# A change to a kernel

A Trainium2 kernel in raw Bass. Each change is traced through the code before it is run; then its result is given, and at the end why.

## The inputs

From the reference program:

~~~python
kernel_name = 'mk_seq_preln_d1_jaxref_r4_22fa54'
~~~

The reference program's inputs, by name, type and shape:

~~~text
L0_attn_hidden_states: float32 [8, 512, 256]
L0_attn_Wq: float32 [256, 256]
L0_attn_Wk: float32 [256, 256]
L0_attn_Wv: float32 [256, 256]
L0_attn_Wo: float32 [256, 256]
L0_attn_rel_emb: float32 [32, 16]
L0_ffn_gate_w: float32 [7, 256]
L0_ffn_expert_bias: float32 [7]
L0_ffn_sw1: float32 [256, 256]
L0_ffn_sb1: float32 [256]
L0_ffn_sw2: float32 [256, 256]
L0_ffn_sb2: float32 [256]
L0_ffn_rw1: float32 [7, 256, 256]
L0_ffn_rb1: float32 [7, 256]
L0_ffn_rw2: float32 [7, 256, 256]
L0_ffn_rb2: float32 [7, 256]
~~~

## The kernel

This version passes the check below. Parts that the changes do not touch are left out, as marked.

~~~python
from contextlib import ExitStack
import concourse.bass as bass
from concourse import mybir
F32 = mybir.dt.float32
F32R = mybir.dt.float32r
BF16 = mybir.dt.bfloat16
U32 = mybir.dt.uint32
ALU = mybir.AluOpType
ACT = mybir.ActivationFunctionType
P = 128
B, S, D = 8, 512, 256
H, DH = 16, 16
TT = S // P
MC = D // P
HG, HPG = 4, 4
NI = HG * B
QUADS = NI // 4
SCALE = DH ** -0.5
NB = 32
FAR = 91
NE = 8
NR = 7
HID = 256
EPS = 1e-5
BIG = 3.0e38
# ... lines 26 to 38 stand in the diff
    return S - 1 - (FAR - 1) - (P - 1) - P * kt
def band(kt):
    return max(0, band_start(kt)), min(S, band_start(kt) + BW)
DW = B // 2 * H * S // P
def den_rows(t, stride, width, late, lead=0):
    return bass.AP(t.tensor, lead + late * (B // 2 * H * stride), [[stride, B // 2 * H], [width, S // width], [1, width]])
def raw(t):
    return t.bitcast(F32)
def wait_apart(engine, passed, sem, value):
    engine.wait_ge(sem, value)
    if not isinstance(value, int):
        engine.sem_inc(passed, 1)
def layer_kernel(nc, x, wqT, wkT, wvT, woT, rel_emb, gateT, expert_bias, w1, b1, w2, b2, low_rows,
# ... lines 52 to 56 left out
    q_dram = dram("q_parts", (B, HG, HPG, DH, 2, S), F32)
    k_dram = dram("k_parts", (B, HG, HPG, DH, 2, S), F32)
    v_dram = dram("v_rows", (B, HG, P, TT * HPG * DH), F32)
    ctx_dram = dram("ctx", (B, HG, P, S), F32)
    bias_dram = dram("bias_by_distance", (H, VLEN), F32)
    bias_parts_dram = dram("bias_parts_by_distance", (2, H, VLEN), F32)
    rden_dram = dram("inverse_denominators", (B, H, S), F32)
    far_dram = dram("bias_far", (H, KF, S), F32)
    top = ExitStack()
    with top:
        def mk(ctx):
            return (lambda n, s, d: ctx.enter_context(nc.sbuf_tensor(n, s, d)),
                    lambda n, s, d: ctx.enter_context(nc.psum_tensor(n, s, d)),
# ... lines 70 to 76 stand in the diff
        x1 = sb("x1", [P, 2, TT, D], F32)
        wo_f = sb("wo_f", [P, MC, D], F32)
        ga_f = sb("ga_f", [P, MC, NR], F32)
        eb = sb("eb", [NR, 1], F32)
# ... lines 81 to 87 left out
        cn_ld, rden_out = sem("cn_ld"), [sem("rden_out0"), sem("rden_out1")]
        c_out = [sem("ctx_out0"), sem("ctx_out1")]
        wst_ld = [sem(f"wst_ld{k}") for k in range(WS)]
        x_ld = [sem("x_ld0"), sem("x_ld1")]
        small_ld = sem("small_ld")
# ... lines 93 to 106 stand in the diff
            qk_out = [sem(f"qk_out{m}") for m in range(4)]
            v_out = sem("v_out")
            loads = attention_loads(locals())
            project(nc, mk, locals())
# ... lines 111 to 146 stand in the diff
        nonlocal count
        ins.then_inc(chain, 1)
        count = count + 1
        wait_apart(pool, passed, chain, count)
    link(pool.tensor_scalar(tmp[:, 0, :], var, EPS, None, ALU.add))
    link(pool.tensor_tensor(rstd, tmp[:, 0, :], half, ALU.pow))
    link(pool.tensor_tensor(tmp[:, 1, :], rstd, rstd, ALU.mult))
    link(pool.tensor_tensor(tmp[:, 1, :], tmp[:, 1, :], tmp[:, 0, :], ALU.mult))
    link(pool.tensor_scalar(tmp[:, 1, :], tmp[:, 1, :], -0.5, 1.5, ALU.mult, ALU.add))
    return count, pool.tensor_tensor(rstd, rstd, tmp[:, 1, :], ALU.mult)
def project(nc, mk, g):
    ident = g["ident"]
    x_t, q_dram, k_dram, v_dram = g["x_t"], g["q_dram"], g["k_dram"], g["v_dram"]
    passed, loads, k_st = g["passed"], g["loads"], g["k_st"]
    with ExitStack() as ctx:
        sb, ps, sem = mk(ctx)
        qk = sb("qk", [P, 4, 2, S], F32R)
        vs = sb("vs", [P, HG, TT, HPG * DH], F32)
        w_f, xt = g["wst"][:, 0:3], g["x1"]
        hot = g["near"][0:NB].rearrange("p j w -> p (j w)")[:, 0:VLEN + TT * S]
# ... lines 167 to 169 left out
        half = sb("half", [P, TT], F32)
# ... lines 171 to 178 left out
        w_loaded, w_hi, w_lo = sem("w_loaded"), sem("w_hi"), sem("w_lo")
        x_loaded = [sem("x_loaded0"), sem("x_loaded1")]
        half_set = sem("half_set")
        st_done, var_done, chain, rstd_done = (sem(n) for n in ("st_done", "var_done", "chain1", "rstd_done"))
        xh_done, xT_mm, hiT, loT = (sem(n) for n in ("xh_done", "xT_mm", "xT_hi", "xT_lo"))
        qk_mm, qk_hi, qk_lo, v_mm, v_done = (sem(n) for n in ("qk_mm", "qk_hi", "qk_lo", "v_mm", "v_copied"))
        rel = sb("rel", [NB, 2 * H], F32)
        bias_sb = sb("bias_sb", [64, S], F32)
        parts_sb = sb("parts_sb", [64, 2, S], F32R)
        far_sb = sb("far_sb", [P, 2, S], F32R)
        rows_f = sb("rows_f", [KM + KF, S], F32)
        rows_r = sb("rows_r", [KM + KF, S], F32R)
        pB = ps("pB", [P, 2, S], F32)
# ... lines 192 to 197 stand in the diff
            def _(sp):
                sp.dma_start(xt[:, 0], x_t[0]).then_inc(x_loaded[0], 16)
                for n, w in enumerate((g["wqT"], g["wkT"], g["wvT"])):
                    sp.dma_start(w_f[:, n], w.rearrange("(c p) f -> p c f", p=P)).then_inc(w_loaded, 16)
                sp.dma_start(xt[:, 1], x_t[1]).then_inc(x_loaded[1], 16)
                def slot(b, par, i, load):
# ... lines 204 to 206 left out
                    for m in range(4):
                        wait_apart(sp, passed, qk_lo, 4 * b + m + 1)
                        dst = (q_dram, k_dram)[m // 2]
                        hg = 2 * (m % 2)
                        sp.dma_start(dst[b, hg:hg + 2].rearrange("g h d a s -> (g h d) a s"),
                                     raw(qk[:, m])).then_inc(qk_out[m], 16)
# ... lines 213 to 219 stand in the diff
                    sp.dma_start(g["bias_parts_dram"].rearrange("a h v -> h a v")[:, :, S * c:S * c + S],
                                 raw(parts_sb[rows])).then_inc(bias_stored, 16)
                for kt in range(TT):
# ... lines 223 to 230 stand in the diff
                slot(1, 1, 0, True)
                with sp.Fori(1, B // 2 - 1) as i:
                    for par in range(2):
# ... lines 234 to 238 left out
                loads["step"](sp, 0, 0)
                slot(B - 1, 1, 3, False)
                for j in range(NEAR_FIRST, HPG):
                    loads["near"](sp, 0, j)
            @block.gpsimd
# ... lines 244 to 249 stand in the diff
                                   base=0, pattern=[[-1, P]], channel_multiplier=1).then_inc(id_done, 1)
                wait_apart(pool, passed, half_set, 1)
                def slot(b, par):
                    wait_apart(pool, passed, var_done, 4 * b + 4)
                    _, last = rsqrt_steps(pool, passed, mv[:, par], half[:], rstd[:, par], rtmp, chain, 5 * b)
                    last.then_inc(rstd_done, 1)
# ... lines 256 to 259 left out
            def _(dve):
# ... lines 261 to 264 left out
                def bias():
                    dve.wait_ge(bias_hi, 1)
                    dve.tensor_copy(bias_sb[:], pB[0:64, 0]).then_inc(bias_done, 1)
                    dve.tensor_tensor(parts_sb[:, 1], pB[0:64, 0], parts_sb[:, 0], ALU.subtract).then_inc(bias_done, 1)
                    dve.wait_ge(bias_hi, 2)
                    dve.tensor_tensor(far_sb[:, 1], pB[:, 1], far_sb[:, 0], ALU.subtract).then_inc(bias_done, 1)
# ... lines 271 to 277 stand in the diff
                    if not (isinstance(b, int) and b == 0):
                        dve.wait_ge(var_done, 4 * b)
                    for t in range(TT):
# ... lines 281 to 284 left out
                def normalise(b, par, first):
# ... lines 286 to 288 left out
                    for t in range(TT):
                        ins = dve.tensor_scalar(xh[:, t], xt[:, par, t], mv[:, par, t, 0:1], rstd[:, par, t:t + 1],
                                                ALU.subtract, ALU.mult)
                        ins.then_inc(xh_done, 1)
# ... lines 293 to 321 left out
            def _(act):
# ... lines 323 to 342 left out
                act.dma_start(rel[:, 0:H], g["rel_emb"]).then_inc(rel_loaded, 16)
                act.dma_start(hot[:, 0:VLEN], g["by_distance"]).then_inc(hot_loaded, 16)
                act.dma_start(hot[:, VLEN:], g["far_table"]).then_inc(hot_loaded, 16)
# ... lines 346 to 361 left out
            def _(pe):
                def turn(b, par, first=False):
# ... lines 364 to 366 left out
                    for c in range(MC):
                        for t in range(TT):
                            ins = pe.transpose(pT[:, c, P * t:P * t + P], xh[:, t, P * c:P * c + P], ident[:])
                        ins.then_inc(xT_mm, 1)
                def slot(b, par, one, first=False):
                    pe.wait_ge(loT, 2 * b + 2)
                    for m in range(4):
# ... lines 374 to 376 left out
                        for k, (c, (a, z)) in enumerate((c, hl) for c in range(MC) for hl in HL):
                            ins = pe.matmul(pQ[:, m % 2], w_p[:, a, w, c, P * h:P * h + P], xT[:, par, z, c],
                                            start=k == 0, stop=k == 5)
                        ins.then_inc(qk_mm, 1)
                    if one:
                        turn(b + 1, 1 - par)
                    for t2 in range(2):
                        if not first:
                            pe.wait_ge(v_done, 2 * b + t2 - 1)
                        for u in range(2):
                            t = 2 * t2 + u
                            for k, (c, (a, z)) in enumerate((c, hl) for c in range(MC) for hl in HL):
                                ins = pe.matmul(pV[:, t2, u], xT[:, par, a, c, P * t:P * t + P], w_p[:, z, 2, c],
                                                start=k == 0, stop=k == 5)
                        ins.then_inc(v_mm, 1)
# ... lines 392 to 395 left out
                for kt in range(TT):
                    ins = pe.matmul(pB[32 * kt:32 * kt + 32, 1], rel[:], hot[:, VLEN + S * kt:VLEN + S * kt + S],
                                    start=True, stop=True)
                ins.then_inc(bias_mm, 1)
# ... lines 400 to 412 left out
def load_context(sp, g, b):
    cn, rb, cn_ld, ctx_dram, rden_dram = g["cn"], g["rb"], g["cn_ld"], g["ctx_dram"], g["rden_dram"]
    for c in range(MC):
        rows = ctx_dram[b, 2 * c:2 * c + 2].rearrange("g (h two r) s -> two (g h) r s", two=2, r=DH)
        sp.dma_start(cn[:, c], rows[0]).then_inc(cn_ld, 16)
# ... lines 418 to 428 stand in the diff
        prob = sb("prob", [P, 2, HPG * TT, S], F32)
        v_aug = sb("v_aug", [P, 2, TT, HPG, 32], F32)
        sums = sb("sums", [P, 4, S], BF16)
        nmax = sb("nmax", [P, 2, TT, 2], F32)
        nparts = sb("nparts", [P, 2, TT, 2, KM], BF16)
        nrest = sb("nrest", [P, 2, TT, 2], F32)
        mrow = sb("mrow", [2 * KM, 2, S], F32R)
        den_ld, den_inv = sem("den_loaded"), sem("den_inverted")
        pS = ps("pS", [P, 3, S], F32)
        pE = ps("pE", [P, 4, S], F32)
        pC = ps("pC", [P, S], F32)
# ... lines 440 to 454 stand in the diff
            wait_apart(engine, passed, g["v_out"], 16 * B)
        with nc.Block() as block:
            @block.sync
            def _(sp):
                for j in range(HPG):
                    if j == 1:
# ... lines 461 to 467 stand in the diff
                    sp.dma_start(ctx_dram[4 * (quad % 2) + r, quad // 2], ctx_sb[:, par]).then_inc(c_out[par], 16)
                def slot(s, u, quad, first=False, load=True, tables=False):
                    if not (first and u < 2):
                        wait_apart(sp, passed, evac, s - 1)
# ... lines 472 to 487 stand in the diff
                    slot(u, u, 0, first=True)
                with sp.Fori(0, HG - 1) as i:
                    for k in (1, 2):
# ... lines 491 to 502 left out
                for u in range(4):
                    slot(NI - 4 + u, u, QUADS - 1, load=False)
                    if u == 1:
                        for par in range(2):
                            wait_apart(sp, passed, c_out[par], 16 * (NI // 2 - 2))
                        sp.dma_start(den[:], den_rows(ctx_dram, 2 * DH * S, DW, 0, DH * S)).then_inc(den_ld, 16)
# ... lines 509 to 513 left out
                for n in (NI - 2, NI - 1):
                    wait_apart(sp, passed, evac, n + 1)
                    store_ctx(QUADS - 1, n % 4, n % 2)
            @block.gpsimd
            def _(pool):
                for par in range(2):
                    pool.memset(v_aug[:, par].rearrange("p a b c -> p (a b c)"), 1.0).then_inc(ones_set, 1)
                pool.sem_inc(split_done, SPLIT0)
                wait_apart(pool, passed, ones_set, 2)
                def split(m, pair):
                    wait_apart(pool, passed, max_done, MAX0 + 16 * m + 8 * pair + 8)
                    wait_apart(pool, passed, turned, TURNED0 + 2 * m + pair - 1)
                    out = nparts[:, pair]
                    c = 3 * (2 * m + pair)
                    pool.tensor_copy(out[:, :, :, 0], nmax[:, pair]).then_inc(nchain, 1)
                    wait_apart(pool, passed, nchain, c + 1)
                    pool.tensor_tensor(nrest[:, pair], nmax[:, pair], out[:, :, :, 0], ALU.subtract).then_inc(nchain, 1)
                    wait_apart(pool, passed, nchain, c + 2)
                    pool.tensor_copy(out[:, :, :, 1], nrest[:, pair]).then_inc(nchain, 1)
                    wait_apart(pool, passed, nchain, c + 3)
                    pool.tensor_tensor(out[:, :, :, 2], nrest[:, pair], out[:, :, :, 1], ALU.subtract).then_inc(split_done, 1)
                with pool.Fori(0, QUADS) as i:
                    for u in range(4):
# ... lines 537 to 539 left out
                        wait_apart(pool, passed, v_ld[u], 16 * (i + 1))
                        wait_apart(pool, passed, pv_done, PV0 + 4 * m - 4)
                        pool.tensor_copy(v_aug[:, u % 2, :, :, 0:DH],
                                         v_raw[:, u].rearrange("p (t h e) -> p t h e", t=TT, h=HPG)).then_inc(v_ready, 1)
# ... lines 544 to 580 stand in the diff
                    for u in range(4):
                        slot(4 * i + u, u, i)
                for u in range(4):
                    slot(NI - 4 + u, u, QUADS - 1, last=True)
# ... lines 585 to 588 left out
            def _(act):
                def copy_max(m, pair, first=False):
                    act.wait_ge(turned, TURNED0 + 2 * m + pair + 1)
                    if not first:
                        act.wait_ge(m_ld[pair], 32 * m)
# ... lines 594 to 622 stand in the diff
                        act.wait_ge(c_out[par], 16 * stores)
                    act.activation(ctx_sb[:, par], pC[:, ORDER[0]], ACT.Copy).then_inc(evac, 1)
                copy_max(0, 0, True)
                send_max(0, 0, 0)
# ... lines 627 to 632 left out
                for u in range(4):
                    slot(NI - 4 + u, u, QUADS - 1, last=True)
                copy_ctx(NI - 2, 0, NI // 2 - 1)
                copy_ctx(NI - 1, 1, NI // 2 - 1)
            @block.tensor
# ... lines 638 to 657 stand in the diff
                    pe.wait_ge(split_done, SPLIT0 + 2 * m + pair + 1)
                    if scored is not None:
                        await_bank(scored, 15, HELD[f"pair {pair}"])
                    for t in range(TT):
                        ins = pe.matmul(pS[0:2 * KM, BANK[f"pair {pair}"], P * t:P * t + P],
# ... lines 663 to 711 stand in the diff
                with pe.Fori(1, QUADS - 1) as i:
                    for u in range(4):
                        slot(4 * i + u, u, i)
                for u in range(4):
                    slot(NI - 4 + u, u, QUADS - 1, last=True)
                for t in range(TT):
                    values(NI - 1, 1, t)
def finish(nc, mk, g):
    passed, ident = g["passed"], g["ident"]
# ... lines 721 to 725 left out
    with ExitStack() as ctx:
        sb, ps, sem = mk(ctx)
# ... lines 728 to 735 left out
        half = sb("half2", [P, TT], F32)
# ... lines 737 to 744 left out
        at = sb("at", [P, TT, 2], F32)
# ... lines 746 to 762 left out
        s = {n: sem(n) for n in names}
        st = [sem("out_st0"), sem("out_st1")]
# ... lines 765 to 775 left out
        with nc.Block() as block:
            @block.sync
            def _(sp):
                for par in range(2):
                    wait_apart(sp, passed, g["c_out"][par], 16 * NI // 2)
                sp.dma_start(den[:], den_rows(ctx_dram, 2 * DH * S, DW, 1, DH * S)).then_inc(s["den_ld"], 16)
# ... lines 782 to 793 left out
                def batch(b, par, i, first, last):
                    if not (isinstance(b, int) and b >= B - 2):
# ... lines 796 to 799 left out
                    if not (isinstance(b, int) and b >= B - 2):
# ... lines 801 to 806 left out
            def _(pool):
                pool.memset(half[:], -0.5).then_inc(s["half_set2"], 1)
                pool.memset(lgT[:], -BIG).then_inc(s["lg_set"], 1)
# ... lines 810 to 812 left out
                def inverse_deviation(b):
                    wait_apart(pool, passed, s["var2"], 4 * b + 4)
                    _, ins = rsqrt_steps(pool, passed, mv, half[:], rstd[:], rtmp, s["chain2"], 5 * b)
                    ins.then_inc(s["rstd2d"], 1)
# ... lines 817 to 820 left out
            def _(dve):
# ... lines 822 to 832 left out
                def residual(b, par, i):
                    dve.wait_ge(x_ld[par], 16 * (i + 1))
                    for t2 in range(2):
                        dve.wait_ge(s["wo_mm"], 2 * b + t2 + 1)
                        dve.tensor_tensor(x1[:, par, 2 * t2:2 * t2 + 2], pX[:, t2].rearrange("p (u d) -> p u d", u=2),
                                          x1[:, par, 2 * t2:2 * t2 + 2], ALU.add).then_inc(s["x1_add"], 1)
# ... lines 839 to 853 left out
                def gate(b):
                    dve.wait_ge(s["g_mm"], b + 1)
                    dve.tensor_scalar(lgT[0:NR], pX[0:NR, 0], eb[:, 0:1], None, ALU.add).then_inc(s["g_copied"], 1)
                def choose(b, par):
                    count = CH * b
                    def link(ins):
                        nonlocal count
                        ins.then_inc(s["chosen"], 1)
                        count = count + 1
                        wait_apart(dve, passed, s["chosen"], count)
                    def spread(t):
                        return t.unsqueeze(2).to_broadcast([P, TT, NE])
                    numbers = number[:].unsqueeze(1).to_broadcast([P, TT, NE])
# ... lines 867 to 913 left out
                def add(b, par, e, first):
                    n = NE * b + e
                    for t in range(TT):
                        if t % 2 == 0:
                            dve.wait_ge(s["d_mm"], 2 * n + t // 2 + 1)
                        row = x1[:, par, t]
# ... lines 920 to 1003 left out
            def _(pe):
                def mix(b, par, stage):
                    again = not (isinstance(b, int) and b == 0)
                    if stage == 2:
# ... lines 1008 to 1010 left out
                        for t2 in range(2):
                            for u in range(2):
                                t = 2 * t2 + u
                                for k, (c, (a, z)) in enumerate((c, hl) for c in range(MC) for hl in HL):
                                    ins = pe.matmul(pX[:, t2, D * u:D * u + D], cT[:, a, c, P * t:P * t + P], wo_p[:, z, c],
                                                    start=k == 0, stop=k == 5)
                            ins.then_inc(s["wo_mm"], 1)
                    if stage == 5:
# ... lines 1019 to 1021 left out
                        for c in range(MC):
                            for t in range(TT):
                                ins = pe.transpose(pX[:, c, P * t:P * t + P], xh[:, t, P * c:P * c + P], ident[:])
                            ins.then_inc(s["xT2_mm"], 1)
                    if stage == 6:
                        pe.wait_ge(s["xT2_lo"], 2 * b + 2)
                        for k, (c, (a, z)) in enumerate((c, hl) for c in range(MC) for hl in HL):
                            ins = pe.matmul(pX[0:NR, 0], ga_p[:, a, c], x2T[:, par, c, z], start=k == 0, stop=k == 5)
                        ins.then_inc(s["g_mm"], 1)
                    if stage == 7:
                        wait_apart(pe, passed, s["g_copied"], b + 1)
                        for t in range(TT):
                            ins = pe.transpose(pX[:, 1, NE * t:NE * t + NE], lgT[:, P * t:P * t + P], ident[0:NE, 0:NE])
# ... lines 1035 to 1092 left out
        far = 8 + (np.log(f / np.float32(8)) / np.float32(math.log(16)) * np.float32(8)).astype(np.int32)
# ... lines 1094 to 1101 left out
    near = hot(bucket(np.where(used, d, 0)), used)
# ... lines 1103 to 1108 left out
    rows = np.zeros((KM + KF, S), np.float32)
# ... lines 1110 to 1119 left out
    near, far, rows = bucket_tables()
# ... lines 1121 to 1141 left out
~~~

## The check

Each version is built for the chip and then run in the instruction-level simulator with its race detector on. The run must end, and the outputs must be finite and agree with the reference within bounds. A version can fail by a data race, a semaphore race, a deadlock, NaN or inf, wrong values, a read of memory that it has not written, or a refusal by the build. The simulator fills memory that was never written with NaN and refuses most reads of bytes that still belong to an earlier tile. The race detector takes semaphore waits and drains, with what follows from them, as order. Queue order serves between TensorE's matmuls and transposes, except in the row-tile case below; on another engine it does not order a compute instruction's write after an earlier compute instruction's read, whatever the distance. It also counts as data races, when nothing orders them, two engines on one PSUM bank and 32-partition quadrant, reads included; two matmuls from different row tiles of one tiling mode into one bank and quadrant; and two Pool instructions in which different Q7 cores both read or both write the same 16 partitions, the cores being counted from each operand's start partition. A wait on an engine's compute instruction covers its earlier compute instructions. Most reads of SBUF or PSUM bytes last written under another tensor's name are refused, padding included.

## Change 1, to the kernel above

~~~diff
--- before.py
+++ after.py
@@ -26,13 +26,13 @@
 VLEN = 1024
 TW = 896
 BW = 2 * (FAR - 1) + P
-KQ = 64
+KQ = 48
 KM = 3
 KF = 8
 KS = KQ + KM + KF
+HALF = P // 2
 RING = 4
 WS = 4
-BY_VECTOR = (2, 5, 7, 9, 11, 13, 14)
 ORDER = (slice(None, None, -1), slice(None))
 HL = ((0, 0), (0, 1), (1, 0))
 def band_start(kt):
@@ -70,7 +70,7 @@
                     lambda n: ctx.enter_context(nc.semaphore(n)))
         sb, _, sem = mk(top)
         ident = sb("ident", [P, P], F32)
-        ident_r = sb("ident_r", [P, P], F32R)
+        place = sb("place", [P, 2, P], F32R)
         ident_b = sb("ident_b", [P, P], BF16)
         passed = sem("passed")
         wst = sb("wst", [P, WS, MC, D], F32)
@@ -93,14 +93,12 @@
         with ExitStack() as ctx:
             sb, _, sem = mk(ctx)
             near = sb("near", [P, HPG, TW], F32)
-            bandT = sb("bandT", [P, HPG, 2, BW], F32R)
-            bandV = sb("bandV", [P, HPG, BW], F32)
-            q_st = sb("q_st", [P, RING, HPG, S], F32R)
-            k_st = sb("k_st", [P, RING, HPG, S], F32R)
+            bandT = sb("bandT", [P, HPG // 2, 2, 2, BW], F32R)
+            q_st = sb("q_st", [P, RING, HPG // 2, S], F32R)
+            k_st = sb("k_st", [P, RING, HPG // 2, S], F32R)
             v_raw = sb("v_raw", [P, RING, TT * HPG * DH], F32)
             near_ld = [sem(f"near_loaded{j}") for j in range(HPG)]
             band_ld = [sem(f"band_loaded{j}") for j in range(HPG)]
-            bandV_ld = [sem(f"bandV_loaded{j}") for j in range(HPG)]
             qk_ld = [sem(f"qk_loaded{r}") for r in range(RING)]
             v_ld = [sem(f"v_loaded{r}") for r in range(RING)]
             rows_set = sem("rows_set")
@@ -111,36 +109,34 @@
             attend(nc, mk, locals())
         finish(nc, mk, locals())
 def attention_loads(g):
-    near, bandT, bandV, q_st, k_st, v_raw = (g[n] for n in ("near", "bandT", "bandV", "q_st", "k_st", "v_raw"))
-    near_ld, band_ld, bandV_ld, qk_ld, v_ld = (g[n] for n in ("near_ld", "band_ld", "bandV_ld", "qk_ld", "v_ld"))
+    near, bandT, q_st, k_st, v_raw = (g[n] for n in ("near", "bandT", "q_st", "k_st", "v_raw"))
+    near_ld, band_ld, qk_ld, v_ld = (g[n] for n in ("near_ld", "band_ld", "qk_ld", "v_ld"))
     q_dram, k_dram, v_dram = g["q_dram"], g["k_dram"], g["v_dram"]
-    def window(t, lead, start, rows, width):
-        return bass.AP(t.tensor, lead + start, [[1, rows], [1, width]])
     def load_near(sp, quad, j):
         head = (quad // 2) * HPG + j
-        sp.dma_start(near[:, j], window(g["bias_dram"], head * VLEN, 0, P, TW)).then_inc(near_ld[j], 16)
+        rows = bass.AP(g["bias_dram"].tensor, head * VLEN, [[1, P], [1, TW]])
+        sp.dma_start(near[:, j], rows).then_inc(near_ld[j], 16)
     def load_band(sp, quad, j):
+        pair, side = divmod(j, 2)
         for a in range(2):
-            lead = ((quad // 2) * HPG + j) * VLEN + a * H * VLEN
-            sp.dma_start(raw(bandT[:, j, a]), window(g["bias_parts_dram"], lead, band_start(0), P, BW)
-                         ).then_inc(band_ld[j], 16)
-    def load_band_whole(sp, quad, j):
-        head = (quad // 2) * HPG + j
-        sp.dma_start(bandV[:, j], window(g["bias_dram"], head * VLEN, band_start(0), P, BW)
-                     ).then_inc(bandV_ld[j], 16)
+            lead = ((quad // 2) * HPG + j) * VLEN + a * H * VLEN + band_start(0)
+            rows = bass.AP(g["bias_parts_dram"].tensor, lead, [[1, HALF], [HALF, 2], [1, BW]])
+            sp.dma_start(raw(bandT[HALF * side:HALF * side + HALF, pair, :, a]), rows).then_inc(band_ld[j], 16)
     def load_step(sp, quad, r):
         b, hg = 4 * (quad % 2) + r, quad // 2
-        for a in range(2):
-            for z in range(2):
-                row = (2 * a + z) * DH
-                sp.dma_start(raw(q_st[row:row + DH, r]), q_dram[b, hg, :, :, a].rearrange("h d s -> d h s")
-                             ).then_inc(qk_ld[r], 16)
-                sp.dma_start(raw(k_st[row:row + DH, r]), k_dram[b, hg, :, :, z].rearrange("h d s -> d h s")
-                             ).then_inc(qk_ld[r], 16)
-        far = bass.AP(g["far_dram"].tensor, (quad // 2) * (HPG * KF * S), [[S, KF], [KF * S, HPG], [1, S]])
-        sp.dma_start(raw(q_st[KQ + KM:KS, r]), far).then_inc(qk_ld[r], 16)
+        for side in range(2):
+            for n, (a, z) in enumerate(HL):
+                row = HALF * side + n * DH
+                sp.dma_start(raw(q_st[row:row + DH, r]),
+                             q_dram[b, hg].rearrange("(p h) d a s -> h a d p s", h=2)[side, a]).then_inc(qk_ld[r], 16)
+                sp.dma_start(raw(k_st[row:row + DH, r]),
+                             k_dram[b, hg].rearrange("(p h) d a s -> h a d p s", h=2)[side, z]).then_inc(qk_ld[r], 16)
+            row = HALF * side + KQ + KM
+            far = bass.AP(g["far_dram"].tensor, ((quad // 2) * HPG + side) * (KF * S),
+                          [[S, KF], [2 * KF * S, HPG // 2], [1, S]])
+            sp.dma_start(raw(q_st[row:row + KF, r]), far).then_inc(qk_ld[r], 16)
         sp.dma_start(v_raw[:, r], v_dram[b, hg]).then_inc(v_ld[r], 16)
-    return {"near": load_near, "band": load_band, "band_whole": load_band_whole, "step": load_step}
+    return {"near": load_near, "band": load_band, "step": load_step}
 def rsqrt_steps(pool, passed, mv, half, rstd, tmp, chain, count):
     var = mv[:, :, 1]
     def link(ins):
@@ -192,6 +188,7 @@
         rel_zero, rel_loaded, hot_loaded, rows_loaded, bias_mm, bias_hi, bias_done, bias_stored, id_zero, id_done = (
             sem(n) for n in ("rel_zero", "rel_loaded", "hot_loaded", "rows_loaded", "bias_mm", "bias_hi", "bias_done",
                              "bias_stored", "id_zero", "id_done"))
+        place_zero = sem("place_zero")
         qk_out, v_out = g["qk_out"], g["v_out"]
         with nc.Block() as block:
             @block.sync
@@ -213,7 +210,7 @@
                     wait_apart(sp, passed, v_done, 2 * b + 2)
                     sp.dma_start(v_dram[b].rearrange("g p x -> p g x"),
                                  vs[:].rearrange("p g t e -> p g (t e)")).then_inc(v_out, 16)
-                wait_apart(sp, passed, bias_done, 6)
+                wait_apart(sp, passed, bias_done, 9)
                 for c in range(2):
                     rows = slice(32 * c, 32 * c + H)
                     sp.dma_start(g["bias_dram"][:, S * c:S * c + S], bias_sb[rows]).then_inc(bias_stored, 16)
@@ -223,8 +220,10 @@
                     sp.dma_start(g["far_dram"].rearrange("h (a k) s -> k h a s", a=2)[kt],
                                  raw(far_sb[32 * kt:32 * kt + H])).then_inc(bias_stored, 16)
                 slot(0, 0, 0, True)
-                sp.dma_start(raw(k_st[KQ:KS]).rearrange("p r j s -> p (r j) s"),
-                             raw(rows_r[:]).unsqueeze(1).to_broadcast([KM + KF, RING * HPG, S])).then_inc(g["rows_set"], 16)
+                for side in range(2):
+                    sp.dma_start(raw(k_st[HALF * side + KQ:HALF * side + KS]).rearrange("p r j s -> p (r j) s"),
+                                 raw(rows_r[:]).unsqueeze(1).to_broadcast([KM + KF, RING * HPG // 2, S])
+                                 ).then_inc(g["rows_set"], 16)
                 wait_apart(sp, passed, bias_stored, 128)
                 for j in range(NEAR_FIRST):
                     loads["near"](sp, 0, j)
@@ -244,6 +243,7 @@
             def _(pool):
                 pool.memset(rel[:], 0.0).then_inc(rel_zero, 1)
                 pool.memset(half[:], -0.5).then_inc(half_set, 1)
+                pool.memset(raw(g["place"][:]).rearrange("p a b -> p (a b)"), 0.0).then_inc(place_zero, 1)
                 pool.memset(ident[:], 0.0).then_inc(id_zero, 1)
                 wait_apart(pool, passed, id_zero, 1)
                 pool.affine_select(out=ident[:], in_=ident[:], compare_op=ALU.not_equal, fill=1.0,
@@ -271,7 +271,12 @@
                     dve.wait_ge(rows_loaded, 16)
                     dve.tensor_copy(rows_r[:], rows_f[:]).then_inc(bias_done, 1)
                     dve.wait_ge(id_done, 1)
-                    dve.tensor_copy(g["ident_r"][:], ident[:]).then_inc(bias_done, 1)
+                    dve.wait_ge(place_zero, 1)
+                    for side in range(2):
+                        rows = slice(HALF * side, HALF * side + HALF)
+                        for half in range(2):
+                            dve.tensor_copy(g["place"][rows, half, HALF * half:HALF * half + HALF],
+                                            ident[rows, rows]).then_inc(bias_done, 1)
                     dve.tensor_copy(g["ident_b"][:], ident[:]).then_inc(bias_done, 1)
                 def statistics(b, par, i):
                     dve.wait_ge(x_loaded[par], 16 * (i + 1))
@@ -418,11 +423,11 @@
         sp.dma_start(rb[:, c], bass.AP(rden_dram.tensor, b * (H * S) + c * (H // MC * S),
                                        [[S, H // MC], [0, DH], [1, S]])).then_inc(cn_ld, 16)
 def attend(nc, mk, g):
-    ident_r, ident_b = g["ident_r"], g["ident_b"]
+    place, ident_b = g["place"], g["ident_b"]
     ctx_dram, rden_dram, loads = g["ctx_dram"], g["rden_dram"], g["loads"]
     ctx_sb, den, c_out, rden_out = g["ctx_sb"], g["den_early"], g["c_out"], g["rden_out"][0]
-    near, bandT, bandV, q_st, k_st, v_raw = (g[n] for n in ("near", "bandT", "bandV", "q_st", "k_st", "v_raw"))
-    near_ld, band_ld, bandV_ld, qk_ld, v_ld = (g[n] for n in ("near_ld", "band_ld", "bandV_ld", "qk_ld", "v_ld"))
+    near, bandT, q_st, k_st, v_raw = (g[n] for n in ("near", "bandT", "q_st", "k_st", "v_raw"))
+    near_ld, band_ld, qk_ld, v_ld = (g[n] for n in ("near_ld", "band_ld", "qk_ld", "v_ld"))
     passed = g["passed"]
     with ExitStack() as ctx:
         sb, ps, sem = mk(ctx)
@@ -440,15 +445,18 @@
         m_ld = [sem("mrow_loaded0"), sem("mrow_loaded1")]
         s_mm, max_done, split_done, nchain, turned, m_copied = (sem(n) for n in (
             "s_mm", "max_done", "split_done", "nchain", "m_turned", "m_copied"))
-        e_mm, biased, exp_done, pv_done, ones_set, v_ready, evac = (sem(n) for n in (
-            "e_mm", "biased", "exp_done", "pv_done", "ones_set", "v_ready", "ctx_copied"))
+        e_mm, exp_done, pv_done, ones_set, v_ready, evac = (sem(n) for n in (
+            "e_mm", "exp_done", "pv_done", "ones_set", "v_ready", "ctx_copied"))
         PV0, TURNED0, SPLIT0, MAX0 = 8, 2, 2, 4
-        LEAD, TURN1, TURN0 = 2, 2, 10
-        PLACES = [*range(TURN1 + 1), "pair 1", *range(TURN1 + 1, TURN0 + 1), "pair 0", *range(TURN0 + 1, 16)]
+        STEPS = HPG // 2 * TT
+        LEAD = 2
+        TURN1, TURN0 = 0, 4
+        def scored_by(step):
+            return 2 * (step + LEAD) + 2
+        PLACES = [*range(scored_by(TURN1)), "pair 1", *range(scored_by(TURN1), scored_by(TURN0)), "pair 0",
+                  *range(scored_by(TURN0), 16)]
         BANK = {what: k % 3 for k, what in enumerate(PLACES)}
         HELD = {what: PLACES[k - 3] for k, what in enumerate(PLACES)}
-        def added(n, r):
-            return len(BY_VECTOR) * n + sum(k < r for k in BY_VECTOR)
         def await_stores(engine):
             for m in range(4):
                 wait_apart(engine, passed, g["qk_out"][m], 16 * B)
@@ -461,7 +469,6 @@
                         await_stores(sp)
                         loads["step"](sp, 0, 1)
                     loads["band"](sp, 0, j)
-                    loads["band_whole"](sp, 0, j)
                 for r in range(2, RING):
                     loads["step"](sp, 0, r)
                 def store_ctx(quad, r, par):
@@ -472,16 +479,14 @@
                         store_ctx(quad - (1 if u < 2 else 0), (u + 2) % 4, u % 2)
                     if u == 2 and tables:
                         for j in range(HPG):
-                            wait_apart(sp, passed, max_done, MAX0 + 16 * (s + 1) + 4 * j + 4)
+                            wait_apart(sp, passed, max_done, MAX0 + 16 * (s + 1) + 8 * (j // 2) + 7 + j % 2)
                             loads["near"](sp, quad + 1, j)
                     if u == 3 and tables:
                         for j in range(HPG):
-                            wait_apart(sp, passed, e_mm, 16 * s + 4 * j + 4)
+                            wait_apart(sp, passed, e_mm, STEPS * s + TT * (j // 2) + TT)
                             loads["band"](sp, quad + 1, j)
-                            wait_apart(sp, passed, biased, added(s, 4 * j + 4))
-                            loads["band_whole"](sp, quad + 1, j)
                     if load:
-                        wait_apart(sp, passed, e_mm, 16 * s + 16)
+                        wait_apart(sp, passed, e_mm, STEPS * s + STEPS)
                         wait_apart(sp, passed, v_ready, s + 1)
                         loads["step"](sp, quad + 1, u)
                 for u in range(4):
@@ -544,37 +549,28 @@
             @block.vector
             def _(dve):
                 dve.sem_inc(max_done, MAX0)
-                def maxima(m, quad, new, r):
-                    j, t = r // 4, r % 4
-                    if new and t == 0:
-                        dve.wait_ge(near_ld[j], 16 * (quad // 2 + 1))
-                    if r % 8 == 0:
-                        dve.wait_ge(split_done, SPLIT0 + 2 * m + j // 2 - 1)
-                    unit = 16 * m + r
-                    dve.wait_ge(s_mm, unit + 1)
-                    wait_apart(dve, passed, max_done, MAX0 + unit - 3)
-                    lead = P * t
-                    dve.tensor_tensor_reduce(sums[:, t], pS[:, BANK[r]], near[:, j, lead:lead + S], -1.0, BIG,
-                                             ALU.add, ALU.min,
-                                             nmax[:, j // 2, t, j % 2:j % 2 + 1]).then_inc(max_done, 1)
-                def add_band(n, u, quad, r):
-                    j, t = r // 4, r % 4
-                    if u == 0:
-                        dve.wait_ge(bandV_ld[j], 16 * (quad // 2 + 1))
-                    dve.wait_ge(e_mm, 16 * n + r + 1)
-                    a, z = band(t)
-                    lead = a - band_start(t)
-                    dve.tensor_tensor(pE[:, t, a:z], pE[:, t, a:z], bandV[:, j, lead:lead + z - a],
-                                      ALU.add).then_inc(biased, 1)
+                def maxima(m, quad, new, step):
+                    pair, t = divmod(step, TT)
+                    for side in range(2):
+                        j, r = 2 * pair + side, 2 * step + side
+                        if new and t == 0:
+                            dve.wait_ge(near_ld[j], 16 * (quad // 2 + 1))
+                        if r % 8 == 0:
+                            dve.wait_ge(split_done, SPLIT0 + 2 * m + pair - 1)
+                        unit = 16 * m + r
+                        dve.wait_ge(s_mm, unit + 1)
+                        wait_apart(dve, passed, max_done, MAX0 + unit - 3)
+                        lead = P * t
+                        dve.tensor_tensor_reduce(sums[:, r % 4], pS[:, BANK[r]], near[:, j, lead:lead + S], -1.0, BIG,
+                                                 ALU.add, ALU.min,
+                                                 nmax[:, pair, t, side:side + 1]).then_inc(max_done, 1)
                 def slot(n, u, quad, last=False):
-                    for r in range(16):
-                        ahead, unit = divmod(16 + r + LEAD, 16)
+                    for step in range(STEPS):
+                        ahead, other = divmod(STEPS + step + LEAD, STEPS)
                         if not (last and u + ahead > 3):
-                            maxima(n + ahead, quad + (u + ahead) // 4, u + ahead == 4, unit)
-                        if r in BY_VECTOR:
-                            add_band(n, u, quad, r)
-                for r in range(16 + LEAD):
-                    maxima(r // 16, 0, r < 16, r % 16)
+                            maxima(n + ahead, quad + (u + ahead) // 4, u + ahead == 4, other)
+                for step in range(STEPS + LEAD):
+                    maxima(step // STEPS, 0, step < STEPS, step % STEPS)
                 for u in range(4):
                     slot(u, u, 0)
                 with dve.Fori(1, QUADS - 1) as i:
@@ -594,29 +590,25 @@
                     act.activation(mrow[:, pair], pS[0:2 * KM, BANK[f"pair {pair}"]], ACT.Copy).then_inc(m_copied, 1)
                 def send_max(m, pair, r):
                     act.wait_ge(m_copied, 2 * m + pair + 1)
-                    for jj in range(2):
-                        act.dma_start(raw(q_st[KQ:KQ + KM, r, 2 * pair + jj]), raw(mrow[KM * jj:KM * jj + KM, pair])
+                    for side in range(2):
+                        row = HALF * side + KQ
+                        act.dma_start(raw(q_st[row:row + KM, r, pair]), raw(mrow[KM * side:KM * side + KM, pair])
                                       ).then_inc(m_ld[pair], 16)
                 def slot(n, u, quad, first=False, last=False):
-                    for r in range(16):
-                        if r == 0 and not (first and u < 2):
+                    for step in range(STEPS):
+                        if step == 0 and not (first and u < 2):
                             act.wait_ge(pv_done, PV0 + 4 * n - 4)
-                        if r in BY_VECTOR:
-                            act.wait_ge(biased, added(n, r) + 1)
-                        else:
-                            act.wait_ge(e_mm, 16 * n + r + 1)
-                        act.activation(prob[:, u % 2, r], pE[:, r % 4], ACT.Exp).then_inc(exp_done, 1)
-                        if r == 1 and not (first and u < 2):
+                        act.wait_ge(e_mm, STEPS * n + step + 1)
+                        act.activation(prob[:, u % 2, 2 * step:2 * step + 2], pE[:, 2 * (step % 2):2 * (step % 2) + 2],
+                                       ACT.Exp).then_inc(exp_done, 1)
+                        if step == 0 and not (first and u < 2):
                             copy_ctx(n - 2, u % 2, 2 * quad + u // 2 - 1)
-                        if r == TURN1 - LEAD:
+                        if step == TURN1:
                             copy_max(n, 1, first and u == 0)
-                        if r == TURN1 - LEAD + 1:
                             send_max(n, 1, u)
-                        if not (last and u == 3):
-                            if r == TURN0 - LEAD:
-                                copy_max(n + 1, 0)
-                            if r == TURN0 - LEAD + 1:
-                                send_max(n + 1, 0, (u + 1) % 4)
+                        if step == TURN0 and not (last and u == 3):
+                            copy_max(n + 1, 0)
+                            send_max(n + 1, 0, (u + 1) % 4)
                 def copy_ctx(n, par, stores):
                     act.wait_ge(pv_done, PV0 + 4 * n + 4)
                     if not isinstance(stores, int) or stores > 0:
@@ -638,20 +630,22 @@
             def _(pe):
                 pe.sem_inc(pv_done, PV0)
                 pe.sem_inc(turned, TURNED0)
-                pe.wait_ge(g["rows_set"], 16)
-                def scores(m, r, rounds, j, t):
-                    unit = 4 * j + t
-                    if unit == 0:
-                        pe.wait_ge(qk_ld[r], 16 * 9 * rounds)
-                    await_bank(m, unit, HELD[unit])
-                    pe.matmul(pS[:, BANK[unit]], q_st[0:KQ, r, j, P * t:P * t + P], k_st[0:KQ, r, j],
-                              start=True, stop=True).then_inc(s_mm, 1)
+                pe.wait_ge(g["rows_set"], 32)
+                def scores(m, r, rounds, step):
+                    pair, t = divmod(step, TT)
+                    if step == 0:
+                        pe.wait_ge(qk_ld[r], 16 * 14 * rounds)
+                    for side in range(2):
+                        unit = 2 * step + side
+                        rows = slice(HALF * side, HALF * side + KQ)
+                        await_bank(m, unit, HELD[unit])
+                        pe.matmul(pS[:, BANK[unit]], q_st[rows, r, pair, P * t:P * t + P], k_st[rows, r, pair],
+                                  start=True, stop=True).then_inc(s_mm, 1)
                 def await_bank(m, unit, held):
-                    if held == "pair 0":
-                        pe.wait_ge(m_copied, 2 * m + 1)
-                    elif held == "pair 1":
-                        if not (isinstance(m, int) and m == 0):
-                            pe.wait_ge(m_copied, 2 * m)
+                    cycle = m - 1 if PLACES.index(unit) < 3 else m
+                    if held in ("pair 0", "pair 1"):
+                        if not (isinstance(cycle, int) and cycle <= (-1 if held == "pair 0" else 0)):
+                            pe.wait_ge(m_copied, 2 * cycle + (1 if held == "pair 0" else 0))
                     else:
                         pe.wait_ge(max_done, MAX0 + 16 * m + held + 1 - (16 if held > unit else 0))
                 def turn_max(m, pair, scored):
@@ -663,49 +657,56 @@
                                         nparts[:, pair, t].rearrange("p a b -> p (a b)"),
                                         ident_b[:], start=True, stop=True)
                     ins.then_inc(turned, 1)
-                def exponents(n, r, j, t, quad, u, first):
-                    unit = 16 * n + 4 * j + t
+                def exponents(n, r, step, quad, u, first):
+                    pair, t = divmod(step, TT)
                     if u == 0 and t == 0:
-                        pe.wait_ge(band_ld[j], 32 * (quad // 2 + 1))
-                    if j % 2 == 0 and t == 0:
-                        pe.wait_ge(m_ld[j // 2], 32 * (n + 1))
-                    if not (first and unit < 4):
-                        pe.wait_ge(exp_done, unit - 3)
-                    ins = pe.matmul(pE[:, t], k_st[0:KS, r, j, P * t:P * t + P], q_st[0:KS, r, j], start=True,
-                                    stop=4 * j + t in BY_VECTOR, skip_group_check=True)
-                    if 4 * j + t not in BY_VECTOR:
-                        a, z = band(t)
-                        lead = a - band_start(t)
+                        for side in range(2):
+                            pe.wait_ge(band_ld[2 * pair + side], 32 * (quad // 2 + 1))
+                    if t == 0:
+                        pe.wait_ge(m_ld[pair], 32 * (n + 1))
+                    if not (first and step < 2):
+                        pe.wait_ge(exp_done, STEPS * n + step - 1)
+                    bank = 2 * (step % 2)
+                    a, z = band(t)
+                    lead = a - band_start(t)
+                    for side in range(2):
+                        rows = slice(HALF * side, HALF * side + KS)
+                        pe.matmul(pE[:, bank + side], k_st[rows, r, pair, P * t:P * t + P], q_st[rows, r, pair],
+                                  start=True, stop=False, skip_group_check=True)
+                    for half in range(2):
                         for part in range(2):
-                            ins = pe.matmul(pE[:, t, a:z], ident_r[:], bandT[:, j, part, lead:lead + z - a],
-                                            start=False, stop=part == 1, skip_group_check=True)
+                            for side in range(2):
+                                rows = slice(HALF * side, HALF * side + HALF)
+                                ins = pe.matmul(pE[:, bank + side, a:z], place[rows, half],
+                                                bandT[rows, pair, half, part, lead:lead + z - a],
+                                                start=False, stop=half == 1 and part == 1, skip_group_check=True)
                     ins.then_inc(e_mm, 1)
                 def values(n, par, t, first=False):
                     if t == 0:
-                        pe.wait_ge(exp_done, 16 * n + 16)
+                        pe.wait_ge(exp_done, STEPS * n + STEPS)
                         pe.wait_ge(v_ready, n + 1)
                         if not first:
                             pe.wait_ge(evac, n)
                     for j in range(HPG):
-                        ins = pe.matmul(pC[32 * j:32 * j + 32], v_aug[:, par, t, j], prob[:, par, 4 * j + t],
+                        at = 8 * (j // 2) + 2 * t + j % 2
+                        ins = pe.matmul(pC[32 * j:32 * j + 32], v_aug[:, par, t, j], prob[:, par, at],
                                         start=t == 0, stop=t == TT - 1, skip_group_check=True)
                     ins.then_inc(pv_done, 1)
                 def slot(n, u, quad, first=False, last=False):
-                    for r in range(16):
-                        j, t = r // 4, r % 4
-                        ahead, unit = divmod(16 + r + LEAD, 16)
+                    for step in range(STEPS):
+                        ahead, other = divmod(STEPS + step + LEAD, STEPS)
                         if not (last and u + ahead > 3):
-                            scores(n + ahead, (u + ahead) % 4, quad + 1 + (u + ahead) // 4, unit // 4, unit % 4)
-                        exponents(n, u, j, t, quad, u, first and u == 0)
-                        if r == TURN1 - LEAD:
+                            scores(n + ahead, (u + ahead) % 4, quad + 1 + (u + ahead) // 4, other)
+                        exponents(n, u, step, quad, u, first and u == 0)
+                        if step == TURN1:
                             turn_max(n, 1, None if last and u == 3 else n + 1)
-                        if r == TURN0 - LEAD and not (last and u == 3):
+                        if step == TURN0 and not (last and u == 3):
                             turn_max(n + 1, 0, n + 1)
-                        if t == 3 and not (first and u == 0):
-                            values(n - 1, (u + 1) % 2, j, first and u == 1)
-                for r in range(16 + LEAD):
-                    scores(r // 16, r // 16, 1, r % 16 // 4, r % 4)
-                    if r == TURN0:
+                        if step % 2 == 1 and not (first and u == 0):
+                            values(n - 1, (u + 1) % 2, step // 2, first and u == 1)
+                for step in range(STEPS + LEAD):
+                    scores(step // STEPS, step // STEPS, 1, step % STEPS)
+                    if step == TURN0 + LEAD:
                         turn_max(0, 0, 0)
                 for u in range(4):
                     slot(u, u, 0, first=True)
~~~

### Trace

1. Hunks in order.
 - Constants: KQ 64→48, so KS = 59; HALF = 64; BY_VECTOR removed.
 - `ident_r` becomes `place` [P,2,P] F32R.
 - `bandT` is [P,2,2,2,308]; `q_st` and `k_st` hold two pairs; `bandV` and its semaphores go.
 - Loaders place heads by (pair, side); `qk_ld` gets 14 DMAs per step.
 - Project: `place_zero`, four `place` copies, `bias_done` 6→9, two `rows_set` DMAs.
 - Attend: PLACES/BANK/HELD rebuilt; `biased` removed; `e_mm` and `exp_done` now count 8 per slot. DVE, ACT and PE loops run over 8 steps of two sides; `await_bank` gains a cycle.

2. Space. `bandT` has 8·308 words as before; `bandV` disappears, the staging halves, and `place` adds 512 B in exchange for `ident_r`. SBUF use falls. PSUM stays 3+4+1 = 8 banks.

3. `place`. Pool zeroes it and increments `place_zero`; DVE waits on `place_zero` and `id_done`, then copies `ident[rows, rows]` into `place[rows, half, 64*half:...]`. Input and output both start at partition 0 or 64. Does the loop name `half` break the Pool tensor `half`? The loop is inside `def bias()`, so it is local there. The count is 3 + 1 (rows_r) + 4 + 1 (ident_b) = 9, equal to the SP wait.

4. Loads. HL has three entries, two DMAs each, plus one far load: 7 per side, 14 in all, matching `16 * 14 * rounds`. Rows are 0–47 and 64–111; far rows are 51–58 and 115–122; maxima rows are 48–50 and 112–114. "(p h) d a s -> h a d p s" puts head 2p+h at pair p, side h, shape [16,2,S], equal to `q_st[row:row+16, r]`. The far pattern steps 2·KF·S from head hg·4+side, the same mapping. Constant k rows: 11 × 8 × S on both sides, and PE waits 32. Every row up to 59 of each half is written before PE reads it.

5. Band. `[[1,64],[64,2],[1,BW]]` gives bandT[64·side+k, pair, half] the window starting at 64·half+k. The product with `place[rows, half]` sends k to output partition 64·half+k, so both halves together make the former identity product. The largest address is 294+127+307 = 728, below 1024. Two DMAs per j give 32 per round, as waited for both sides.

6. Row tiles. Side 0 uses partitions 0.., side 1 uses 64.., with K of 48, 59 or 64. Do two row tiles write one PSUM bank unordered? In pE, side s always writes `bank + side` with bank 0 or 2: banks 0 and 2 come from the lower tile only, 1 and 3 from the upper. Accumulations into each bank stay in one tile, where queue order serves, and `start=True` clears only that bank. pS does mix sides and needs the next step.

7. pS. `scored_by(0)` = 6 and `scored_by(4)` = 14, so PLACES is 0–5, pair 1, 6–13, pair 0, 14, 15. Banks: units 0,3 → 0; pair 1 → 0; 6 → 1; 7 → 2; 8,11 → 0; pair 0 → 0; 14 → 1; 15 → 2. Unit 0 holds pair 0, at index 0, so its cycle is m-1, and it waits `m_copied` ≥ 2(m-1)+1. That is exactly copy_max(m-1, 0), since (m,p) is copy 2m+p+1. Unit 8 holds pair 1 and waits 2m, which is copy_max(m-1, 1), issued in slot m-1.

8. At m = 0 unit 8 skips its wait. Can it overwrite unit 3, from the other row tile, in bank 0? Unit 6, earlier in the queue, waits for max_done ≥ 4+4+1, and DVE works in unit order, so maximum 3 has finished. Units 1 and 2 hold 14 and 15 of the previous batch; the "-16" makes that right. The turns wait for units 3 and 11. In the last slot `scored` is None, but exponents step 0 has waited for `m_ld[0]`, which follows ACT's copy of pair 0 from bank 0.

9. pE reuse. Step s waits for exp_done 8n+s-1, that is through step s-2, the last user of its two banks. ACT waits 8n+step+1; `e_mm` sits on the last of the ten matmuls (side 1, part 1, half 1), and a wait covers the earlier ones. DVE no longer touches pE, so deleting `biased` leaves no reader or writer unguarded.

10. Maxima. r = 2·step+side; pair 0 is r 0–7, matching Pool's threshold 16m+8·pair+8. `sums[:, r % 4]` is reused after max_done covers unit-4. `nmax` reuse at r%8 = 0 waits for the previous split of that pair. The near reload for j waits 8·(j//2)+7+j%2, which is one past its last r (6+side in the pair). The band reload waits 8s+4·(j//2)+4. Both are exact.

11. Values. `at = 8*(j//2)+2*t+j%2` equals 2·step+side, the slot ACT fills by `2*step:2*step+2`. `prob` reuse waits pv_done 8+4n-4, through values(n-2). pC keeps its evac wait.

12. Circular waits. Slot n: PE runs scores step 2, exponents 0, turn (n,1); ACT does exp 0, copy_ctx(n-2), copy_max(n,1). values(n-2) ran in slot n-1, so copy_ctx returns. values(n-1) at step 1 needs that evac, already reachable. Scores step 4 (PE step 2) needs copy (n,1), from ACT step 0. Turn (n+1,0) at step 4 needs maxima 0–7 and 11 of n+1, all scored. At step 6, unit 0 of n+2 needs copy (n+1,0), from ACT step 4. Prelude: turn (0,0) follows step 6 (unit 13), and ACT's copy lets batch 1's unit 0 go. In the last slot the work ahead is dropped alike on PE, DVE and ACT.

13. Could SP stall DVE at a table change? At u = 2, near j = 0 needs r 6 of s+1, scored in slot s step 1; DVE wants it at step 6. Near j = 2 needs r 14, DVE's step 5. No loop. Pool's order in lines 537–539 is not printed; turn (m,0) needs split(m,0) before the v copy of m, just as the earlier schedule with its turn at unit 8 of slot m-1 did.

14. Maxima rows. ACT sends `mrow[KM*side:...]` to row 64·side+48, pair; turn_max writes row KM·side+k from nparts (side, k). Two DMAs per pair give 32, awaited at t == 0 of the pair. Their targets were last read by exponents four batches back, before the `e_mm` ACT has seen.

15. Accuracy. Dropping the lo·lo product is the HL scheme already used in the projections; its size is second order in the split. The exponents and maxima use the same products.

16. Weighing: no fault was found on a printed line. The riskiest new access is the reuse of pS banks by opposite row tiles, above all unit 8 at m = 0, closed by unit 6's `max_done` wait. The Trainium skill does not say anything against fp32r operands in 64-row tiles; that and the unprinted Pool lines remain as doubt. A pass is forecast.

Verdict before the run: it passes the check (chance of passing: 80 in 100).

### Result

The version passed the check. It also gave the right result on a Trainium2 chip.

## Why change 1 passed

A near version deadlocked:

~~~text
DeadlockException: Deadlock detected!
simulate(): machine quiescent with 34 timeline(s) still parked — deadlock:
  core 0 I-1343: parked on SemWait { wait: SyncWait { sync_type: semaphore, id: 175, ant_name: Some("e_mm"), wait_mode: sem_ge_imm, wait_value: Some(8), wait_reg: None }, receive_overhead_ns: 0 }
  core 0 I-2027: parked on SemWait { wait: SyncWait { sync_type: semaphore, id: 170, ant_name: Some("max_done"), wait_mode: sem_ge_reg, wait_value: None, wait_reg: Some("Pool_tmp_2024") }, receive_overhead_ns: 8 }
[cut]
~~~

From that version to this one:

~~~diff
--- before.py
+++ after.py
@@ -643,9 +643,8 @@
                                   start=True, stop=True).then_inc(s_mm, 1)
                 def await_bank(m, unit, held):
-                    if held == "pair 0":
-                        pe.wait_ge(m_copied, 2 * m + 1)
-                    elif held == "pair 1":
-                        if not (isinstance(m, int) and m == 0):
-                            pe.wait_ge(m_copied, 2 * m)
+                    cycle = m - 1 if PLACES.index(unit) < 3 else m
+                    if held in ("pair 0", "pair 1"):
+                        if not (isinstance(cycle, int) and cycle <= (-1 if held == "pair 0" else 0)):
+                            pe.wait_ge(m_copied, 2 * cycle + (1 if held == "pair 0" else 0))
                     else:
                         pe.wait_ge(max_done, MAX0 + 16 * m + held + 1 - (16 if held > unit else 0))
~~~

The place most easily broken is the pS bank wait of unit 0. With the new `PLACES` (18 entries, `"pair 0"` at index 15), `HELD[0]` is `PLACES[-3]`, so unit 0 of batch m reuses the bank of batch m-1's pair 0. `cycle = m - 1 if PLACES.index(unit) < 3 else m` makes its wait `m_copied` ≥ 2m-1, and the `isinstance` test on `cycle` below it skips the wait at m = 0.

The near version waits `2 * m + 1` there. The first score of batch 0 then needs `m_copied` ≥ 1, while that copy needs `turn_max(0, 0, 0)`, issued later on the same TensorE queue. Nothing is scored.

The message fits: I-1343 is parked on `e_mm` ≥ 8, likely SP's `STEPS * s + STEPS` at s = 0. I-2027, whose register is `Pool_tmp_2024`, is parked on `max_done`, likely in `split`. The TensorE wait itself is not in the uncut part.

In the kernel before the change the same lines were safe: `"pair 0"` stood at index 12 and was held by unit 13 of the same batch, after the turn that follows unit 10. The deciding rule, that a wait may not need work queued behind it on its own engine, follows from the code's issue order.

The trace in hindsight. Step 7 decided the result: unit 0 at index 0 takes cycle m-1 and waits 2(m-1)+1, the m-1 pair 0 copy, and step 12 shows the later unit 0 waits are met. Neither says that the wait is skipped at m = 0; the near version lacked both that skip and the step back to cycle m-1. Of the waits skipped at m = 0, step 8 treats only unit 8's. Step 13 rests partly on unprinted Pool lines, and the simulator's pass shows that order does not stall. The doubt over fp32r operands in 64-row tiles is settled for this kernel by the simulator pass and separately by the right result on the chip.

To carry over. When a rotation of PSUM banks is reordered, recompute for each unit which batch's occupant it displaces, wrap-around included, and check that the first trip's wait needs nothing queued later on the same engine.
